# A change to a kernel

A Trainium2 kernel in raw Bass. Each change is traced through the code before it is run; then its result is given, and at the end why.

## The inputs

The reference program's inputs, by name, type and shape:

~~~text
L0_attn_hidden_states: float32 [2, 1024, 256]
L0_attn_Wx: float32 [128, 256]
L0_attn_bx: float32 [128]
L0_attn_Wz: float32 [512, 256]
L0_attn_bz: float32 [512]
L0_attn_conv_w: float32 [512, 1, 4]
L0_attn_conv_b: float32 [512]
L0_attn_WB: float32 [128, 256]
L0_attn_WC: float32 [512, 256]
L0_attn_Wdt_down: float32 [128, 256]
L0_attn_Wdt: float32 [512, 128]
L0_attn_bdt: float32 [512]
L0_attn_A_log: float32 [512, 16]
L0_attn_D: float32 [512]
L0_attn_Wout: float32 [256, 512]
L0_attn_bout: float32 [256]
L0_ffn_gate_kernel: float32 [256, 8]
L0_ffn_w0_kernel: float32 [8, 256, 512]
L0_ffn_w1_kernel: float32 [8, 256, 512]
L0_ffn_wo_kernel: float32 [8, 512, 256]
L0_c: float32 [2, 256]
L0_wmod: float32 [256, 1536]
~~~

## The kernel

This version passes the check below. Parts that the changes do not touch are left out, as marked.

~~~python
from contextlib import ExitStack
import numpy as np
import concourse.bass as bass
from concourse import mybir
F32 = mybir.dt.float32
BF16 = mybir.dt.bfloat16
U32 = mybir.dt.uint32
I32 = mybir.dt.int32
ALU = mybir.AluOpType
ACT = mybir.ActivationFunctionType
AX = mybir.AxisListType
P = 128
NB = 2
L = 1024
DM = 256
DIN = 512
DXB = 128
DS = 16
DC = 4
NE = 8
MLP = 512
T = NB * L
NT = T // P
NTB = L // P
KD = DM // P
CH = DIN // P
HF = 512
BLK = P // DS
NG = NB * CH
GS = NG * DS
# ... lines 31 to 35 left out
RC = 4
HR = 4
PR = 2
SHARED = (2, 6, 10, 14)
# ... lines 40 to 56 stand in the diff
        def sb(name, shape, dt=F32):
# ... lines 58 to 64 stand in the diff
        C_dram = nc.dram_tensor("C_scratch", (NB * DIN, L), F32, kind="Internal").ap()
        PS = ctx.enter_context(nc.psum_tensor("PS", [P, 8, HF], F32))
        x_tok = sb("x_tok", [P, NT, DM])
        hT = sb("hT", [P, KD, T])
        uT = sb("uT", [P, NB * CH, L])
        col = sb("col", [P, NCOL])
        bdt2 = sb("bdt2", [P, CH])
        bx_rows = sb("bx_rows", [P, 1])
        acol = sb("acol", [P, CH, DS])
        negA = sb("negA", [P, NB, CH * DS])
        state_rows = sb("state_rows", [P, HB * DS])
        ident = sb("ident", [P, P])
# ... lines 77 to 83 stand in the diff
        grow = sb("grow", [P, NB, 4, DM])
        gate_sb = sb("gate_sb", [P, KD, NE])
        wz_sb = sb("wz_sb", [P, KD, DIN])
# ... lines 87 to 95 stand in the diff
        btab = sb("btab", [P, NS])
# ... lines 97 to 102 stand in the diff
        Y = sb("Y", [P, NB * CH * L])
        POOL = 2 * NE * KD * MLP + NT * XW
        pool = sb("pool", [P, POOL])
        def carve(area, size):
            at = [0]
            def take(n, dt=F32):
                words = n if dt is not BF16 else n // 2
                a = area[:, at[0]:at[0] + words]
                at[0] += words
                assert at[0] <= size, at[0]
                return a if dt is F32 else a.bitcast(dt)
            return take
        take = carve(Y, NB * CH * L)
# ... lines 116 to 127 left out
        take = carve(pool, POOL)
# ... lines 129 to 143 left out
        take = carve(pool, POOL)
# ... lines 145 to 152 left out
        take = carve(pool, POOL)
        w0_sb = take(NE * KD * MLP).rearrange("p (e k n) -> p e k n", e=NE, k=KD)
        w1_sb = take(NE * KD * MLP).rearrange("p (e k n) -> p e k n", e=NE, k=KD)
        h2row = take(NT * XW).rearrange("p (t n) -> p t n", t=NT)
        take = carve(hT[:, :, :].rearrange("p k n -> p (k n)"), KD * T)
# ... lines 158 to 161 left out
        idx2 = take(NT * 2).rearrange("p (q i t) -> p q i t", q=NQ, i=2)
        lgt = take(NT * NE).rearrange("p (t n) -> p t n", t=NT)
        oh = take(2 * NT * NE).rearrange("p (q i t n) -> p q i t n", q=NQ, i=2, t=TQ)
        ohp = take(2 * NT * NE).rearrange("p (q i t n) -> p q i t n", q=NQ, i=2, t=TQ)
        ohs = take(NT * NE, BF16).rearrange("p (t n) -> p t n", t=NT)
        sums = take(NQ * NE, BF16).rearrange("p (q n) -> p q n", q=NQ)
        gsum = take(NQ * NE).rearrange("p (q n) -> p q n", q=NQ)
# ... lines 169 to 171 left out
        e_rows = take(NE)
        place = take(NT * NE).rearrange("p (t n) -> p t n", t=NT)
        posf = take(2 * NT).rearrange("p (q i t) -> p q i t", q=NQ, i=2)
        cnt = take(NE)
# ... lines 176 to 183 stand in the diff
        xgT = take(2 * KD * P).rearrange("p (r k n) -> p r k n", r=2, k=KD)
        sil = take(2 * MLP).rearrange("p (r n) -> p r n", r=2)
        inter = take(2 * MLP).rearrange("p (r n) -> p r n", r=2)
        intT = take(2 * MLP).rearrange("p (r k n) -> p r k n", r=2, k=KM)
        yo = take(2 * DM).rearrange("p (r n) -> p r n", r=2)
        gsel = take(2 * DM).rearrange("p (r n) -> p r n", r=2)
        x_in, small_in, w_in, sels_in = [sem(f"x_in{q}") for q in range(4)], sem("small_in"), sem("w_in"), sem("sels_in")
        cT_in, ident_in, wmod_col_in, wmod_row_in, wa_in, wC_in = (sem(n) for n in ("cT_in", "ident_in", "wmod_col_in", "wmod_row_in", "wa_in", "wC_in"))
        silu_c, mod_mm, mod_step, rows_out, grow_in = (sem(n) for n in ("silu_c", "mod_mm", "mod_step", "rows_out", "grow_in"))
        col_done, zero_done, nhalf_done = sem("col_done"), sem("zero_done"), sem("nhalf_done")
        acol_mm, acol_turned, acol_out, acol_in = (sem(n) for n in ("acol_mm", "acol_turned", "acol_out", "acol_in"))
        stat_done, aggr_done, rstd_done = sem("stat_done"), sem("aggr_done"), sem("rstd_done")
        xn_done, turned, h_done = sem("xn_done"), sem("turned"), sem("h_done")
        six_mm, six_copied, x_mm, dt_mm, C_mm, C_copied = (sem(n) for n in ("six_mm", "six_copied", "x_mm", "dt_mm", "C_mm", "C_copied"))
        bx_in, heads_done, conv_by_done, w_conv_mm, w_conv_done = (
            sem(n) for n in ("bx_in", "heads_done", "conv_by_done", "w_conv_mm", "w_conv_done"))
        xpad_done, u_done, conv_mm, taps_in = sem("xpad_done"), sem("u_done"), sem("conv_mm"), [sem("taps_in0"), sem("taps_in1")]
        sp_abs, sp_exp, sp_w, sp_ln, sp_k, sp_sub, sp_min = (
            sem(n) for n in ("sp_abs", "sp_exp", "sp_w", "sp_ln", "sp_k", "sp_sub", "sp_min"))
        dt_free, delta_done, du_done = sem("dt_free"), sem("delta_done"), sem("du_done")
        B_hi, B_rest, B_mid, B_lo = (sem(n) for n in ("B_hi", "B_rest", "B_mid", "B_lo"))
        B_out, C_out = sem("B_out"), [sem("C_out0"), sem("C_out1")]
        a_over, b_over, c_over, passed = sem("a_over"), sem("b_over"), sem("c_over"), sem("passed")
        sel_done, stk_free = sem("sel_done"), sem("stk_free")
        stk_in, crep_in = [sem("stk_in0"), sem("stk_in1")], [sem(f"crep_in{h}") for h in range(RC)]
# ... lines 209 to 215 stand in the diff
            sem(n) for n in ("o_mm", "x2_step", "stat2_done", "aggr2_done", "rstd2_done", "centred"))
# ... lines 217 to 227 stand in the diff
            return sum(j < k for j in SHARED)
        def pair(bank):
            return PS[:, bank:bank + 2, :].rearrange("p a n -> p (a n)")
        x_dram = x.rearrange("(t p) n -> p t n", p=P)
# ... lines 232 to 234 left out
        def _(sp):
            wmod_rows = wmod.rearrange("(k p) n -> p k n", p=P)
            def x_rows(q):
                sp.dma_start(x_tok[:, 4 * q:4 * q + 4, :], x_dram[:, 4 * q:4 * q + 4, :]).then_inc(x_in[q], 16)
# ... lines 239 to 255 left out
            for r in range(2):
                sp.sem_inc(C_out[r], 16)
                sp.sem_inc(taps_in[r], 16)
            sp.sem_inc(B_out, 16 * CH)
# ... lines 260 to 264 left out
            sp.dma_start(grow[:, :, :, :].rearrange("p b i n -> p (b i n)"),
                         rows_dram.rearrange("b n -> (b n)").unsqueeze(0).broadcast_to([P, NB * 4 * DM])).then_inc(grow_in, 16)
            with sp.Fori(0, NB) as b:
                def C_to_dram(c):
                    sp.wait_ge(C_copied, b * CH + (c + 2))
                    sp.dma_start(C_dram[bass.ds(b * DIN + c * P, P), :], C_st[:, c % 2, :]).then_inc(C_out[c % 2], 16)
# ... lines 271 to 279 left out
                for c in range(CH):
                    sp.dma_start(B_dram[bass.ds(b * CH + c, 1)].rearrange("g a i n -> i (g a) n"),
                                 B_parts[32 * c:32 * c + 32, :, :]).then_inc(B_out, 16)
                for c in range(CH):
# ... lines 284 to 297 stand in the diff
                             B_dram[bass.ds(g2 * 2 + r, 1)].rearrange("g a i n -> (g a i) n")).then_inc(stk_in[r], 16)
            def C_of(g2, last):
                for r in range(2):
                    for k in range(DS):
                        sp.wait_ge(prod_done, g2 * (2 * DS) + (r * DS + k + 1))
# ... lines 303 to 310 stand in the diff
            B_of(0, 0)
            with sp.Fori(0, NG // 2 - 1) as g2:
                C_of(g2, False)
            C_of(NG // 2 - 1, True)
            sp.wait_ge(b_over, 4)
# ... lines 316 to 345 stand in the diff
            pe.wait_ge(silu_c, 1)
            for j in range(2 * KD):
                for k in range(KD):
                    m = pe.matmul(PS[:, 0, NB * j:NB * j + NB], wmod_sb[:, k, P * j:P * j + P], sc[:, k, :],
# ... lines 350 to 353 left out
            pe.transpose(PS[0:DIN // BLK, 1, 0:P], col[:, AL:NCOL], ident[:, :]).then_inc(acol_mm, 1)
            pe.wait_ge(conv_by_done, 1)
            for c in range(CH):
                m = pe.transpose(PS[:, 2, P * c:P * c + P], conv_by[:, c, :], ident[:, :])
# ... lines 358 to 377 left out
            pe.sem_inc(C_copied, 1)
            pe.sem_inc(dt_free, 1)
            pe.sem_inc(u_done, 2)
            pe.sem_inc(conv_mm, 2)
# ... lines 382 to 435 left out
            pe.sem_inc(sz_done, 2)
            with pe.Fori(0, NB) as b:
                for c in range(CH):
                    pe.wait_ge(sz_done, b * CH + (c + 1))
# ... lines 440 to 444 left out
            pe.sem_inc(dbu_done, 1)
            pe.sem_inc(yev_done, 1)
            def front(g2, r, k):
# ... lines 448 to 458 left out
                if k == DS - 1:
                    pe.wait_ge(brep_mm, n)
                    pe.sem_inc(stk_free, 1)
# ... lines 462 to 484 left out
            with pe.Fori(0, NG // 2 - 1) as g2:
                blocks_of(g2, False)
            blocks_of(NG // 2 - 1, True)
            pe.drain().then_inc(b_over, 1)
            pe.wait_ge(b_over, 4)
            pe.wait_ge(folded, 2)
            def outward_y(t):
# ... lines 492 to 501 stand in the diff
                pe.wait_ge(h2_rows, t + 1)
                if t >= 2:
                    pe.wait_ge(h2_done, t - 1)
                for k in range(KD):
                    m = pe.transpose(PS[:, 4 + t % 2, P * k:P * k + P], h2row[:, t, P * k:P * k + P], ident[:, :])
                m.then_inc(h2_mm, 1)
            def logits(t):
# ... lines 509 to 512 left out
                for k in range(KD):
                    m = pe.matmul(PS[:, 6 + q % 2, NE * i:NE * i + NE], h2s[:, t % 2, k, :], gate_sb[:, k, :],
                                  start=k == 0, stop=k == KD - 1)
                m.then_inc(g_mm, 1)
            def ranks(q):
                pe.wait_ge(picked, q + 1)
                for i in range(TQ + (q == NQ - 1)):
                    to = PS[:, 6 + q % 2, P + NE * i:P + NE * i + NE]
                    parts = [(ones, ohs[:, TQ * q + j, :]) for j in range(i)]
                    if q:
                        parts.append((ones, sums[:, q, :]))
                    if i < TQ:
                        parts.append((tri, ohs[:, TQ * q + i, :]))
# ... lines 526 to 536 stand in the diff
                        turn_h2(t)
                    if stage < NQ - 1:
# ... lines 539 to 544 stand in the diff
                pe.wait_ge(xT_done, s2 * 2 + (r + 1))
                for k in range(KD):
                    m = pe.transpose(PS[:, 0, P * k:P * k + P], xg[:, r, P * k:P * k + P], ident[:, :])
                m.then_inc(xT_mm, 1)
            def expert_of(s2, r):
                return pe.value_load(etab[0:1, bass.ds(s2 * 2 + r, 1)], min_val=0, max_val=NE - 1)
# ... lines 551 to 573 left out
            pe.wait_ge(c_over, 3)
            pe.wait_ge(w01_in, 16 * 2 * NE)
            pe.wait_ge(wo_in, 16 * NE)
            pe.sem_inc(xT_done, 1)
            pe.sem_inc(inter_done, 2)
            pe.sem_inc(iT_done, 1)
            pe.sem_inc(yo_done, 2)
# ... lines 581 to 599 left out
        def _(act):
# ... lines 601 to 603 left out
            act.dma_start(tri_f[:, :], consts[:, CTRI:CTRI + P]).then_inc(small_in, 16)
            act.dma_start(iota8[:, :], consts[:, CI8:CI8 + NE]).then_inc(small_in, 16)
            act.dma_start(iota_s[:, :], consts[:, CIS:CIS + NS]).then_inc(small_in, 16)
# ... lines 607 to 616 left out
            act.activation(w_conv, PS[:, 2, :].rearrange("p (c m) -> p c m", c=CH), ACT.Copy).then_inc(w_conv_done, 1)
# ... lines 618 to 667 left out
            for b in range(NB):
                act.activation(negA[:, b, :], acol[:, :, :].rearrange("p c s -> p (c s)"), ACT.Exp).then_inc(col_done, 1)
# ... lines 670 to 676 left out
            with act.Fori(0, NB) as b:
                for c in range(CH):
                    act.wait_ge(z_mm, b * CH + (c + 1))
                    act.activation(szT[:, bass.ds(b * CH + c, 1), :], pair(2 * (c % 2)), ACT.Silu,
                                   bias=col[:, BZ + c:BZ + c + 1]).then_inc(sz_done, 1)
            act.drain().then_inc(a_over, 1)
            act.wait_ge(a_over, 4)
            act.sem_inc(scan_done, 2)
            decay = negA[:, :, :].rearrange("p b n -> p (b n)")
            def decays(g2, r, k):
                n = r * DS + k
                act.wait_ge(scan_done, g2 * (2 * DS) + (n + 1))
                act.activation(pair(2 * (k % 2)).unsqueeze(1),
                               delta[:, bass.ds(g2 * 2 + r, 1), :], ACT.Exp,
                               scale=decay[:, bass.ds(g2 * (2 * DS) + n, 1)]).then_inc(exp_done, 1)
            def spread_B(g2, r, k):
                act.wait_ge(brep_mm, g2 * (2 * DS) + (r * DS + k + 1))
                act.activation(spread[:, :], pair(4), ACT.Copy).then_inc(spread_in, 1)
            def leave(g2, r):
                act.wait_ge(ysum_done, g2 * (2 * DS) + ((r + 1) * DS + RC))
                act.sem_inc(passed, 1)
                act.activation(uT[:, bass.ds(g2 * 2 + r, 1), :], pair(6).unsqueeze(1),
                               ACT.Copy).then_inc(yev_done, 1)
            def skip(g2, r):
                chunk = uT[:, bass.ds(g2 * 2 + r, 1), :]
                act.wait_ge(du_done, g2 * 2 + (r + 1))
                act.activation(chunk, chunk, ACT.Copy, scale=Dcol[:, bass.ds(g2 * 2 + r, 1)]).then_inc(ud_done, 1)
# ... lines 704 to 718 left out
            def take_h2(t):
# ... lines 720 to 722 left out
                act.activation(h2s[:, t % 2], PS[:, 4 + t % 2, 0:DM].rearrange("p (k n) -> p k n", k=KD), ACT.Copy).then_inc(h2_done, 1)
            def gap_exp(q):
                tiles = slice(TQ * q, TQ * q + TQ)
                act.wait_ge(gap_done, q + 1)
                act.activation(w12[:, 1, tiles], w12[:, 0, tiles], ACT.Exp).then_inc(ex_done, 1)
# ... lines 728 to 734 left out
            act.drain().then_inc(c_over, 1)
            def take_rows(s2, r):
                act.wait_ge(xT_mm, s2 * 2 + (r + 1))
# ... lines 738 to 740 left out
            def silu_h(s2, r):
                act.wait_ge(h0_mm, s2 * 2 + (r + 1))
                act.wait_ge(inter_done, s2 * 2 + (r + 1))
                act.activation(sil[:, r, :], PS[:, 2 + 2 * r, :], ACT.Silu).then_inc(sil_done, 1)
            act.wait_ge(c_over, 3)
            act.sem_inc(h01_mm, 2)
# ... lines 747 to 757 left out
        def _(dve):
            dve.wait_ge(ident_in, 16)
            dve.tensor_reduce(heads, ident[:, :].rearrange("p (h i s) -> p h s i", h=HB, s=DS), AX.X, ALU.add).then_inc(heads_done, 1)
            def measured_x(q):
                dve.wait_ge(x_in[q], 16)
                for t in range(4 * q, 4 * q + 4):
                    dve.bn_stats(stat[:, t, :], x_tok[:, t, :]).then_inc(stat_done, 1)
# ... lines 765 to 768 left out
            def normal_x(b):
                dve.wait_ge(rstd_done, b * 2 + 2)
                for j in range(2):
                    if b:
                        dve.wait_ge(turned, (b - 1) * 2 + (j + 1))
                    for t in range(4):
                        at = b * NTB + (4 * j + t)
                        dve.tensor_scalar(xn[:, j, t, :], x_tok[:, at, :], mv[:, at, 0:1],
                                          rstd[:, at:at + 1], ALU.subtract, ALU.mult).then_inc(xn_done, 1)
# ... lines 778 to 780 left out
            dve.tensor_tensor(conv_by.rearrange("p c (k r) -> p (c k) r", k=DC),
                              heads.rearrange("p h s -> p (h s)").unsqueeze(1).broadcast_to([P, CH * DC, HB * DS]),
                              col[:, CW:CW + CH * DC].unsqueeze(2).broadcast_to([P, CH * DC, HB * DS]), ALU.mult).then_inc(conv_by_done, 1)
# ... lines 784 to 786 left out
            dve.tensor_copy(aturn.rearrange("n (k s) -> n k s", k=BLK),
                            PS[0:DIN // BLK, 1, 0:P].rearrange("n (s k) -> n k s", k=BLK)).then_inc(acol_turned, 1)
            dve.wait_ge(mod_mm, 1)
            dve.tensor_copy(modc[:, :, :], PS[:, 0, 0:2 * KD * NB].rearrange("p (j b) -> p j b", b=NB)).then_inc(mod_step, 1)
            dve.wait_ge(mod_step, 1)
            dve.tensor_scalar(modc[:, KD:2 * KD, :], modc[:, KD:2 * KD, :], 1.0, None, ALU.add).then_inc(mod_step, 1)
# ... lines 793 to 797 left out
            dve.tensor_copy(mod_rows[:, 3, :], PS[0:NB, 3, DM:2 * DM]).then_inc(mod_step, 1)
            dve.tensor_copy(mod_rows[:, 0, :], PS[0:NB, 3, 0:DM]).then_inc(mod_step, 1)
            dve.tensor_copy(mod_rows[:, 1, :], PS[0:NB, 1, DM:2 * DM]).then_inc(mod_step, 1)
            dve.tensor_scalar(mod_rows[:, 2, :], PS[0:NB, 1, 0:DM], 1.0, None, ALU.add).then_inc(mod_step, 1)
            normal_x(1)
            dve.wait_ge(mod_step, 6)
            gates = mod_rows[:, 0:2, :].rearrange("p i n -> p (i n)")
            dve.tensor_scalar(gate_tmp[:, 0], gates, 0.0, 2.0, ALU.is_ge, ALU.mult).then_inc(mod_step, 1)
            dve.scalar_tensor_tensor(gate_tmp[:, 1], gates, -1.0, gates, ALU.mult, ALU.max).then_inc(mod_step, 1)
            dve.wait_ge(mod_step, 8)
# ... lines 808 to 820 stand in the diff
            dve.tensor_scalar(bdt2[:, :], col[:, BDT:BDT + CH], 2.0, None, ALU.mult).then_inc(zero_done, 1)
            dve.sem_inc(sp_min, 2)
            with dve.Fori(0, NB) as b:
                def one_plus(c):
                    dve.wait_ge(sp_exp, b * CH + (c + 1))
                    dve.tensor_scalar(spw[:, c % 2, :], spa[:, c % 2, :], 1.0, None, ALU.add).then_inc(sp_w, 1)
                def rounding(c):
                    dve.wait_ge(sp_ln, b * CH + (c + 1))
                    dve.scalar_tensor_tensor(spw[:, c % 2, :], spw[:, c % 2, :], -1.0, spa[:, c % 2, :],
                                             ALU.add, ALU.subtract).then_inc(sp_k, 1)
                def delta_of(c):
                    dve.wait_ge(sp_k, b * CH + (c + 1))
                    dve.tensor_tensor(spl[:, c % 2, :], spl[:, c % 2, :], spw[:, c % 2, :], ALU.subtract).then_inc(sp_sub, 1)
# ... lines 834 to 838 left out
                    dve.tensor_tensor(chunk, spl[:, c % 2:c % 2 + 1, :], chunk, ALU.add).then_inc(delta_done, 1)
# ... lines 840 to 848 left out
                dve.tensor_tensor(B_st, B_st, B_parts[:, 0, :], ALU.subtract).then_inc(B_rest, 1)
                one_plus(1)
                dve.wait_ge(B_mid, b + 1)
                dve.tensor_tensor(B_parts[:, 2, :], B_st, B_parts[:, 1, :], ALU.subtract).then_inc(B_lo, 1)
# ... lines 853 to 867 left out
            dve.tensor_scalar(negA[:, :, :], negA[:, :, :], -1.0, None, ALU.mult).then_inc(col_done, 1)
# ... lines 869 to 871 left out
            dve.tensor_tensor(wout0[:, :, :], wout_sb[:, :, :], ga[0].broadcast_to([P, CH, DM]), ALU.mult).then_inc(folded, 1)
            dve.wait_ge(folded, 1)
            dve.tensor_tensor(wout_sb[:, :, :], wout_sb[:, :, :], ga[1].broadcast_to([P, CH, DM]), ALU.mult).then_inc(folded, 1)
            dve.wait_ge(folded, 2)
            for b in range(NB):
                mine = x_tok[:, NTB * b:NTB * b + NTB, :]
                dve.tensor_tensor(grow[:, b, 0, :], grow[:, b, 0, :], row, ALU.mult).then_inc(bout_done, 1)
                dve.wait_ge(bout_done, 2 * b + 1)
                dve.tensor_tensor(mine, mine, ga[b].broadcast_to([P, NTB, DM]), ALU.add).then_inc(bout_done, 1)
            dve.drain().then_inc(a_over, 1)
            dve.wait_ge(a_over, 4)
            def drive(g2, r, k):
# ... lines 884 to 888 left out
                dve.tensor_tensor(dbu[:, owned_to(k) % 2, :], pair(4), du[:, r, :], ALU.mult).then_inc(dbu_done, 1)
            def scan(g2, r, k):
# ... lines 891 to 899 left out
                dve.tensor_tensor_scan(hst[:, k % HR, :], pair(2 * (k % 2)), driven, 0.0,
                                       ALU.mult, ALU.add).then_inc(scan_done, 1)
# ... lines 902 to 911 left out
            with dve.Fori(0, NG // 2 - 1) as g2:
                driven_of(g2, False)
            driven_of(NG // 2 - 1, True)
            dve.drain().then_inc(b_over, 1)
            dve.wait_ge(b_over, 4)
            route = [0]
            def step(ins):
                ins.then_inc(route_step, 1)
                route[0] += 1
# ... lines 921 to 932 stand in the diff
            def gathered(t):
                dve.wait_ge(stat2_done, t + 1)
                dve.bn_aggr(mv[:, t, :], stat[:, t, :]).then_inc(aggr2_done, 1)
            def centre(t):
# ... lines 937 to 939 left out
                dve.scalar_tensor_tensor(x2n[:, t % TQ, :], x_tok[:, t, :], mv[:, t, 0:1], grow[:, t // NTB, 2, :],
                                         ALU.subtract, ALU.mult).then_inc(centred, 1)
            def h2_of(t):
                dve.wait_ge(centred, t + 1)
                dve.wait_ge(rstd2_done, 2 * (t // TQ) + 2)
                dve.scalar_tensor_tensor(h2row[:, t, 0:DM], x2n[:, t % TQ, :], rstd[:, t:t + 1], grow[:, t // NTB, 3, :],
                                         ALU.mult, ALU.add).then_inc(h2_rows, 1)
            def pick(q):
                tiles = slice(TQ * q, TQ * q + TQ)
# ... lines 949 to 956 left out
                dve.tensor_tensor(w12[:, 0, tiles], top8[:, tiles, 1], top8[:, tiles, 0], ALU.subtract).then_inc(gap_done, 1)
# ... lines 958 to 963 left out
                step(dve.tensor_tensor(ohs[:, tiles, :], oh[:, q, 0], oh[:, q, 1], ALU.add))
                settled()
                dve.sem_inc(picked, 1)
                if q < NQ - 1:
                    step(dve.tensor_reduce(gsum[:, q, :], ohs[:, tiles, :].rearrange("p t n -> p n t"), AX.X, ALU.add))
                    settled()
                    if q:
                        step(dve.tensor_tensor(sums[:, q + 1, :], sums[:, q, :], gsum[:, q, :], ALU.add))
                    else:
                        step(dve.tensor_copy(sums[:, q + 1, :], gsum[:, q, :]))
            def weights(q):
# ... lines 975 to 987 stand in the diff
                step(dve.tensor_tensor(place[:, tiles, :], PS[:, 6 + q % 2, P:P + TQ * NE].rearrange("p (t n) -> p t n", n=NE),
                                       e_rows.unsqueeze(1).broadcast_to([P, TQ, NE]), ALU.add))
                settled()
                dve.sem_inc(rank_read, 1)
                step(dve.tensor_tensor(ohp[:, q], oh[:, q], place[:, tiles, :].unsqueeze(1).broadcast_to([P, 2, TQ, NE]), ALU.mult))
# ... lines 993 to 999 stand in the diff
                dve.tensor_tensor(uT[:, c, :], uT[:, c, :], szT[:, c, :], ALU.mult).then_inc(gated, 1)
            for stage in range(NQ + 3):
                if stage < NQ:
                    first = TQ * stage
                    if stage == 0:
                        gate_y(CH)
                    added_y(first)
                    if stage == 0:
                        gate_y(CH + 1)
                    added_y(first + 1)
                    if stage == 0:
# ... lines 1011 to 1024 left out
                if 0 <= stage - 1 < NQ:
                    first = TQ * (stage - 1)
# ... lines 1027 to 1030 left out
                if 0 <= stage - 2 < NQ:
                    pick(stage - 2)
                if stage >= NQ + 1:
                    weights(stage - 3)
                    place_of(stage - 3)
            step(dve.tensor_copy(cnt, PS[:, 6 + (NQ - 1) % 2, P + TQ * NE:P + TQ * NE + NE]))
            settled()
            step(dve.tensor_scalar(cnti, cnt, float(P - 1), None, ALU.add))
            settled()
            step(dve.tensor_scalar(cnti, cnti, 7, None, ALU.arith_shift_right))
            settled()
# ... lines 1042 to 1048 stand in the diff
            settled()
            step(dve.tensor_reduce(ef[:, :], reach.rearrange("p j s -> p s j"), AX.X, ALU.add))
            settled()
# ... lines 1052 to 1062 stand in the diff
                dve.wait_ge(h01_mm, s2 * 2 + (r + 3))
                dve.wait_ge(iT_mm, s2 * 2 + (r + 1))
                dve.tensor_tensor(inter[:, r, :], sil[:, r, :], PS[:, 3 + 2 * r, :], ALU.mult).then_inc(inter_done, 1)
            def take_inter(s2, r):
                dve.wait_ge(iT_mm, s2 * 2 + (r + 3))
                dve.wait_ge(oe_mm, s2 * 2 + (r + 1))
                dve.tensor_copy(intT[:, r].rearrange("p k n -> p (k n)"), PS[:, 1, :]).then_inc(iT_done, 1)
# ... lines 1070 to 1084 stand in the diff
                dve.wait_ge(gsel_done, s2 * 2 + (r + 1))
                dve.wait_ge(oe_mm, s2 * 2 + (r + 3))
                dve.wait_ge(yo_free, s2 * 2 + (r + 1))
                dve.scalar_tensor_tensor(yo[:, r, :], PS[:, 6 + r, 0:DM], wtab[:, slot], gsel[:, r, :],
                                         ALU.mult, ALU.mult).then_inc(yo_done, 1)
            dve.tensor_tensor(grow[:, 1, 1, :], grow[:, 1, 1, :], grow[:, 0, 1, :], ALU.subtract).then_inc(regated, 1)
            dve.wait_ge(c_over, 3)
            dve.wait_ge(regated, 1)
            dve.sem_inc(iT_mm, 2)
            dve.sem_inc(oe_mm, 2)
# ... lines 1095 to 1113 left out
        def _(gp):
            gp.memset(nhalf[:, :], -0.5).then_inc(nhalf_done, 1)
            gp.wait_ge(nhalf_done, 1)
            for b in range(NB):
                half = slice(NTB * b, NTB * b + NTB)
                gp.wait_ge(aggr_done, NTB * b + NTB)
                gp.tensor_scalar(rstd[:, half], mv[:, half, 1], EPS, None, ALU.add).then_inc(rstd_done, 1)
# ... lines 1121 to 1124 left out
            def times_u(g2, r):
                gp.tensor_tensor(du[:, r:r + 1, :], delta[:, bass.ds(g2 * 2 + r, 1), :], uT[:, bass.ds(g2 * 2 + r, 1), :],
                                 ALU.mult).then_inc(du_done, 1)
            def weigh(g2, r, k):
# ... lines 1129 to 1132 left out
                gp.tensor_tensor(prod[:, k % PR, :], hst[:, k % HR, :], crep[:, k % RC, :], ALU.mult).then_inc(prod_done, 1)
            def gate_y(g2, r):
                chunk = bass.ds(g2 * 2 + r, 1)
                gp.wait_ge(yev_done, g2 * 2 + (r + 2))
                gp.sem_inc(passed, 1)
                gp.tensor_tensor(uT[:, chunk, :], uT[:, chunk, :], szT[:, chunk, :], ALU.mult).then_inc(gated, 1)
# ... lines 1139 to 1149 left out
            def share(g2, r, k):
                gp.wait_ge(du_done, g2 * 2 + (r + 1))
                gp.wait_ge(spread_in, g2 * (2 * len(SHARED)) + (r * len(SHARED) + shared_to(k) + 1))
                gp.tensor_tensor(spread[:, :], spread[:, :], du[:, r, :], ALU.mult).then_inc(shared_done, 1)
            gp.sem_inc(ysum_done, RC)
            times_u(0, 0)
            weighed_of(0, False, False)
            with gp.Fori(1, CH // 2 + 1) as g2:
                weighed_of(g2, False, True)
# ... lines 1159 to 1190 stand in the diff
                    gp.sem_inc(yo_free, 1)
# ... lines 1192 to 1197 stand in the diff
    import concourse.bacc as _bacc
    from concourse import mybir as _mybir
    from concourse.bass_utils import run_bass_kernel_spmd as _run
    a = {k[3:]: _np.asarray(v) for k, v in inputs.items()}
    at = {k.replace("attn_", ""): v for k, v in a.items()}
# ... lines 1203 to 1205 left out
    def repeated(v):
        v = v.reshape(DXB // DS, 1, DS, -1)
        return _np.broadcast_to(v, (DXB // DS, DIN // DXB, DS, v.shape[-1])).reshape(DIN, -1)
# ... lines 1209 to 1239 left out
~~~

## The check

Each version is built for the chip and then run in the instruction-level simulator with its race detector on. The run must end, and the outputs must be finite and agree with the reference within bounds. A version can fail by a data race, a semaphore race, a deadlock, NaN or inf, wrong values, a read of memory that it has not written, or a refusal by the build. The simulator fills memory that was never written with NaN and refuses most reads of bytes that still belong to an earlier tile.

## Change 1, to the kernel above

~~~diff
--- before.py
+++ after.py
@@ -40,17 +40,14 @@
 OWN = DS - len(SHARED)
 NS = (2 * T - NE) // P + NE
 EPS = 1e-5
-XW = DM + 5
+XW = DM + 4
 BX, CB, BDT, DD, BZ, CW, AL = 0, CH, 2 * CH, 3 * CH, 4 * CH, 5 * CH, 5 * CH + CH * DC
 NCOL = AL + DIN // BLK
 CI8, CIS, CYW, CTRI = P, P + NE, P + NE + NS, P + NE + NS + 2 * P - BLK
 SPAIRS = (NS - 3) // 2
-XR = NE * T + 8 * P
-ZS = 2
-NZ = XR // (ZS * P)
 NQ = 4
 TQ = NT // NQ
-assert NS % 2 and XR % (ZS * P) == 0 and NZ >= NG * 8
+assert NS % 2 and NE * NT == P
 def adaln_mamba_moe(nc, x, cols, rows, consts, sels, cT, wmod, wx, wz, wB, wC, wdd, wdt, wout, gate, w0, w1, wo, out):
     ctx = ExitStack()
     with ctx:
@@ -58,7 +55,7 @@
             return ctx.enter_context(nc.sbuf_tensor(name, shape, dt))
         def sem(name):
             return ctx.enter_context(nc.semaphore(name))
-        xs_dram = nc.dram_tensor("expert_in_scratch", (XR, XW), F32, kind="Internal").ap()
+        h2_dram = nc.dram_tensor("expert_in_scratch", (T, XW), F32, kind="Internal").ap()
         rows_dram = nc.dram_tensor("mod_rows_scratch", (NB, 4 * DM), F32, kind="Internal").ap()
         B_dram = nc.dram_tensor("B_parts_scratch", (NG, PARTS, 32, L), BF16, kind="Internal").ap()
         A_dram = nc.dram_tensor("A_scratch", (DIN, DS), F32, kind="Internal").ap()
@@ -77,7 +74,6 @@
         iota8 = sb("iota8", [P, NE])
         iota_s = sb("iota_s", [P, NS])
         tri_f = sb("tri_f", [P, P])
-        zrow = sb("zrow", [P, ZS * XW])
         since = sb("since", [P, 1])
         Dcol = sb("Dcol", [P, NB * CH])
         modc = sb("modc", [P, 2 * KD, NB])
@@ -87,9 +83,9 @@
         wout_sb = sb("wout_sb", [P, CH, DM])
         wout0 = sb("wout0", [P, CH, DM])
         w12 = sb("w12", [P, 4, NT])
-        posu = sb("posu", [P, 2, NT], U32)
+        from_end = sb("from_end", [P, NT])
         etab = sb("etab", [P, NS], I32)
-        rtab = sb("rtab", [P, NS], I32)
+        gtab = sb("gtab", [P, NS], U32)
         ef = sb("ef", [P, NS])
         wsel = sb("wsel", [P, NS])
         wtab = sb("wtab", [P, NS])
@@ -97,6 +93,7 @@
         ptab = sb("ptab", [P, NS], U32)
         nhalf = sb("nhalf", [P, NT])
         spread = sb("spread", [P, L])
+        by_place1 = sb("by_place1", [P, TQ, P])
         stat = sb("stat", [P, NT, 6])
         mv = sb("mv", [P, NT, 2])
         rstd = sb("rstd", [P, NT])
@@ -176,8 +173,17 @@
         cnti = take(NE, I32)
         off = take(NE)
         fall = take(NE)
+        from_row = take(NS)
+        token_by = negA[:, :, :].rearrange("p b n -> p (b n)")
         reach = take((NE - 1) * NS).rearrange("p (j s) -> p j s", s=NS)
-        rf = take(NS)
+        slot_at = take(NS)
+        by_place0 = take(TQ * P).rearrange("p (t n) -> p t n", t=TQ)
+        iota128 = take(P)
+        places = take(2 * 2 * TQ, I32).rearrange("p (w i t) -> p w i t", w=2, i=2)
+        place_f = take(2 * 2 * TQ).rearrange("p (w i t) -> p w i t", w=2, i=2)
+        pos_i = take(2 * TQ, I32).rearrange("p (i t) -> p i t", i=2)
+        by_place = (by_place0, by_place1)
+        by_row = spread[:, :].rearrange("p (i t n) -> p i t n", i=2, t=TQ)
         wo_sb = Y[:, :].rearrange("p (e k n) -> p e k n", e=NE, k=KM)
         take = carve(uT[:, :, :].rearrange("p c n -> p (c n)"), NB * CH * L)
         xg = take(2 * XW).rearrange("p (r n) -> p r n", r=2)
@@ -209,7 +215,7 @@
         brep_mm, exp_done, dbu_done, ud_done = sem("brep_mm"), sem("exp_done"), sem("dbu_done"), sem("ud_done")
         spread_in, shared_done = sem("spread_in"), sem("shared_done")
         scan_done, prod_done, ysum_done, yev_done = sem("scan_done"), sem("prod_done"), sem("ysum_done"), sem("yev_done")
-        d_done, zero_rows, xs_zeroed, z_mm, sz_done = (sem(n) for n in ("d_done", "zero_rows", "xs_zeroed", "z_mm", "sz_done"))
+        d_done, since_done, z_mm, sz_done = (sem(n) for n in ("d_done", "since_done", "z_mm", "sz_done"))
         folded, gated, bout_done = (sem(n) for n in ("folded", "gated", "bout_done"))
         regated = sem("regated")
         o_mm, x2_step, stat2_done, aggr2_done, rstd2_done, centred = (
@@ -217,11 +223,11 @@
         h2_rows, h2_mm, h2_done, g_mm = (sem(n) for n in ("h2_rows", "h2_mm", "h2_done", "g_mm"))
         route_step, gap_done, ex_done, max_done, index_done, picked, rank_mm, rank_read, count_mm = (
             sem(n) for n in ("route_step", "gap_done", "ex_done", "max_done", "index_done", "picked", "rank_mm", "rank_read", "count_mm"))
-        w01_in, wo_in, sent, xg_in = sem("w01_in"), sem("wo_in"), sem("sent"), [sem("xg_in0"), sem("xg_in1")]
+        w01_in, wo_in, weighted, h2_out, xg_in = sem("w01_in"), sem("wo_in"), sem("weighted"), sem("h2_out"), [sem("xg_in0"), sem("xg_in1")]
         xT_mm, xT_done, h0_mm, h01_mm, sil_done, inter_done = (sem(n) for n in ("xT_mm", "xT_done", "h0_mm", "h01_mm", "sil_done", "inter_done"))
         iT_mm, iT_done, oe_mm, yo_done = (sem(n) for n in ("iT_mm", "iT_done", "oe_mm", "yo_done"))
         x2_out, noted, meta_done, gsel_done, yo_free, added = (sem(n) for n in ("x2_out", "noted", "meta_done", "gsel_done", "yo_free", "added"))
-        placed = sem("placed")
+        placed, place_mm, turned_back, token_mm = (sem(n) for n in ("placed", "place_mm", "turned_back", "token_mm"))
         def owned_to(k):
             return k - shared_to(k)
         def shared_to(k):
@@ -284,14 +290,8 @@
                     C_to_dram(c)
             for landed, n in [(B_out, CH * (1 + NB) - 1)] + [(o, NB * CH // 2) for o in C_out]:
                 sp.wait_ge(landed, 16 * (1 + n))
-            def zeros(i):
-                sp.dma_start(xs_dram[bass.ds(i * (ZS * P), ZS * P), :].rearrange("(n p) c -> p n c", p=P),
-                             zrow[:, :].rearrange("p (n c) -> p n c", c=XW)).then_inc(xs_zeroed, 16)
             sp.wait_ge(a_over, 4)
             sp.sem_inc(stk_free, 1)
-            sp.wait_ge(zero_rows, 4)
-            for i in range(NG * 8, NZ):
-                zeros(i)
             sp.sem_inc(prod_done, RC)
             def B_of(g2, r):
                 sp.dma_start(stk[0:PARTS * 32, r, :],
@@ -303,8 +303,6 @@
                         sp.dma_start(crep[:, k % RC, :],
                                      C_dram.rearrange("(h s) n -> h s n", s=DS)[bass.ds((g2 * 2 + r) * HC, HC), k, :]
                                      .unsqueeze(1).broadcast_to([HC, DS, L])).then_inc(crep_in[k % RC], 16)
-                        if k % 2 == 0:
-                            zeros((g2 * 2 + r) * 8 + k // 2)
                         if k == DS // 2 and not (last and r == 1):
                             sp.wait_ge(stk_free, g2 * 2 + (r + 1))
                             B_of(g2 + r, 1 - r)
@@ -316,30 +314,22 @@
             for dst, src in ((w0_sb, w0), (w1_sb, w1)):
                 for e in range(NE):
                     sp.dma_start(dst[:, e], src[e].rearrange("(k p) n -> p k n", p=P)).then_inc(w01_in, 16)
-            for q in range(NQ):
+            sp.wait_ge(gated, CH * NB)
+            for e in range(NE):
+                sp.dma_start(wo_sb[:, e], wo[e].rearrange("(k p) n -> p k n", p=P)).then_inc(wo_in, 16)
+            def x2_to_out(q):
                 tiles = slice(TQ * q, TQ * q + TQ)
                 sp.wait_ge(x2_step, TQ * q + TQ)
                 sp.dma_start(out_dram[:, tiles, :], x_tok[:, tiles, :]).then_inc(x2_out, 16)
-            sp.wait_ge(c_over, 3)
-            for e in range(NE):
-                sp.dma_start(wo_sb[:, e], wo[e].rearrange("(k p) n -> p k n", p=P)).then_inc(wo_in, 16)
-            sp.wait_ge(sent, 16 * 2 * NT)
-            def row_of(slot):
-                return sp.value_load(rtab[0:1, bass.ds(slot, 1)], min_val=0, max_val=XR - P)
-            def rows_in(first, r):
-                sp.dma_start(xg[:, r, :], xs_dram[bass.ds(first, P), :]).then_inc(xg_in[r], 16)
-            rows_in(row_of(0), 0)
-            rows_in(row_of(1), 1)
-            with sp.Fori(0, SPAIRS) as s2:
-                for r in range(2):
-                    first = row_of(s2 * 2 + (r + 2))
-                    sp.wait_ge(xT_mm, s2 * 2 + (r + 1))
-                    sp.sem_inc(passed, 1)
-                    sp.wait_ge(meta_done, s2 * 8 + 4 * (r + 1))
-                    rows_in(first, r)
-            sp.wait_ge(xT_mm, NS - 2)
-            sp.wait_ge(meta_done, 4 * (NS - 2))
-            rows_in(row_of(NS - 1), 0)
+            def h2_to_dram(q):
+                tiles = slice(TQ * q, TQ * q + TQ)
+                sp.wait_ge(weighted, q + 1)
+                sp.dma_start(h2_dram.rearrange("(t p) c -> p t c", p=P)[:, tiles, :], h2row[:, tiles, :]).then_inc(h2_out, 16)
+            sp.wait_ge(noted, 1)
+            for q in range(NQ):
+                x2_to_out(q)
+            for q in range(NQ):
+                h2_to_dram(q)
         @block.tensor
         def _(pe):
             pe.wait_ge(wmod_col_in, 16)
@@ -492,10 +482,10 @@
                 b, at = t // NTB, t % NTB * P
                 if t == NTB:
                     pe.wait_ge(gated, CH * NB)
-                if t >= 4:
-                    pe.wait_ge(x2_step, t - 3)
+                if t >= 3:
+                    pe.wait_ge(x2_step, t - 2)
                 for k in range(CH):
-                    m = pe.matmul(PS[:, t % 4, 0:DM], uT[:, b * CH + k, at:at + P], (wout0, wout_sb)[b][:, k, :],
+                    m = pe.matmul(PS[:, t % 3, 0:DM], uT[:, b * CH + k, at:at + P], (wout0, wout_sb)[b][:, k, :],
                                   start=k == 0, stop=k == CH - 1)
                 m.then_inc(o_mm, 1)
             def turn_h2(t):
@@ -526,11 +516,19 @@
                     for n, (w, rhs) in enumerate(parts):
                         m = pe.matmul(to, w, rhs, start=n == 0, stop=n == len(parts) - 1)
                 m.then_inc(rank_mm, 1)
+            def tokens_by_place(q):
+                pe.wait_ge(placed, q + 1)
+                for i in range(2):
+                    for j in range(TQ):
+                        m = pe.matmul(PS[:, 3, 0:P], by_place[i][:, j, :], by_row[:, i, j, :],
+                                      start=q == 0 and i == 0 and j == 0, stop=q == NQ - 1 and i == 1 and j == TQ - 1)
+                m.then_inc(place_mm, 1)
             for t in range(TQ):
                 outward_y(t)
             for stage in range(NQ + 3):
                 if 0 <= stage - 3 < NQ:
                     ranks(stage - 3)
+                    tokens_by_place(stage - 3)
                 for i in range(TQ):
                     t = TQ * (stage - 1) + i
                     if 0 <= t < NT:
@@ -539,6 +537,8 @@
                         outward_y(TQ * (stage + 1) + i)
                     if 0 <= t < NT:
                         logits(t)
+            pe.wait_ge(turned_back, 2)
+            pe.matmul(PS[:, 6 + NQ % 2, 0:NS], token_by, slot_at, start=True, stop=True).then_inc(token_mm, 1)
             pe.drain().then_inc(c_over, 1)
             def turn(s2, r):
                 pe.wait_ge(xg_in[r], s2 * 16 + 16)
@@ -808,13 +808,9 @@
             dve.tensor_scalar(gate_tmp[:, 1], gate_tmp[:, 1], 0.25, None, ALU.max).then_inc(mod_step, 1)
             dve.wait_ge(mod_step, 9)
             dve.scalar_tensor_tensor(gates, gate_tmp[:, 0], -1.0, gate_tmp[:, 1], ALU.add, ALU.mult).then_inc(mod_step, 1)
-            dve.memset(zrow[:, :], 0.0).then_inc(zero_rows, 1)
-            dve.tensor_reduce(since[:, :], tri_f[:, :], AX.X, ALU.add).then_inc(zero_rows, 1)
-            dve.wait_ge(zero_rows, 2)
-            dve.tensor_scalar(zrow[:, :].rearrange("p (n c) -> p n c", c=XW)[:, :, DM],
-                              since[:, :].broadcast_to([P, ZS]), float(1 - P), None, ALU.add).then_inc(zero_rows, 1)
-            dve.wait_ge(zero_rows, 3)
-            dve.tensor_scalar(since[:, :], since[:, :], float(T + 1 - P), None, ALU.add).then_inc(zero_rows, 1)
+            dve.tensor_reduce(since[:, :], tri_f[:, :], AX.X, ALU.add).then_inc(since_done, 1)
+            dve.wait_ge(since_done, 1)
+            dve.tensor_scalar(since[:, :], since[:, :], float(T + 1 - P), None, ALU.add).then_inc(since_done, 1)
             for b in range(NB):
                 dve.tensor_copy(Dcol[:, CH * b:CH * b + CH], col[:, DD:DD + CH]).then_inc(d_done, 1)
             dve.memset(x_pad[:, 0:DC - 1], 0.0).then_inc(zero_done, 1)
@@ -921,12 +917,15 @@
             def settled():
                 dve.wait_ge(route_step, route[0])
             step(dve.tensor_copy(tri, tri_f[:, :]))
+            step(dve.tensor_scalar(from_row, iota_s[:, :], -1.0, float(T), ALU.mult, ALU.add))
+            step(dve.scalar_tensor_tensor(iota128.rearrange("p (a n) -> p a n", n=NE), iota_s[:, 0:NT].unsqueeze(2).broadcast_to([P, NT, NE]),
+                                          float(NE), iota8[:, :].unsqueeze(1).broadcast_to([P, NT, NE]), ALU.mult, ALU.add))
             step(dve.memset(ones, 1.0))
             step(dve.memset(onef, 1.0))
             step(dve.tensor_scalar(e_rows, iota8[:, :], float(T), None, ALU.mult))
             def added_y(t):
                 dve.wait_ge(o_mm, t + 1)
-                dve.tensor_tensor(x_tok[:, t, :], PS[:, t % 4, 0:DM], x_tok[:, t, :], ALU.add).then_inc(x2_step, 1)
+                dve.tensor_tensor(x_tok[:, t, :], PS[:, t % 3, 0:DM], x_tok[:, t, :], ALU.add).then_inc(x2_step, 1)
             def measured(t):
                 dve.wait_ge(x2_step, t + 1)
                 dve.bn_stats(stat[:, t, :], x_tok[:, t, :]).then_inc(stat2_done, 1)
@@ -975,13 +974,15 @@
                 tiles = slice(TQ * q, TQ * q + TQ)
                 dve.wait_ge(ex_done, q + 1)
                 step(dve.tensor_scalar(w12[:, 2, tiles], w12[:, 1, tiles], 1.0, None, ALU.add))
-                step(dve.tensor_copy(h2row[:, tiles, DM + 2], idx2[:, q, 0, :]))
+                step(dve.tensor_copy(h2row[:, tiles, DM + 1], idx2[:, q, 0, :]))
                 settled()
                 step(dve.reciprocal(w12[:, 2, tiles], w12[:, 2, tiles]))
                 settled()
-                step(dve.tensor_tensor(h2row[:, tiles, DM + 4], w12[:, 1, tiles], w12[:, 2, tiles], ALU.mult))
-                settled()
-                step(dve.tensor_tensor(h2row[:, tiles, DM + 3], w12[:, 2, tiles], h2row[:, tiles, DM + 4], ALU.subtract))
+                step(dve.tensor_tensor(h2row[:, tiles, DM + 3], w12[:, 1, tiles], w12[:, 2, tiles], ALU.mult))
+                settled()
+                step(dve.tensor_tensor(h2row[:, tiles, DM + 2], w12[:, 2, tiles], h2row[:, tiles, DM + 3], ALU.subtract))
+                settled()
+                dve.sem_inc(weighted, 1)
             def place_of(q):
                 tiles = slice(TQ * q, TQ * q + TQ)
                 dve.wait_ge(rank_mm, q + 1)
@@ -993,7 +994,22 @@
                 settled()
                 step(dve.tensor_reduce(posf[:, q], ohp[:, q], AX.X, ALU.add))
                 settled()
-                step(dve.tensor_copy(posu[:, :, tiles], posf[:, q]))
+                step(dve.tensor_copy(pos_i, posf[:, q]))
+                settled()
+                step(dve.tensor_scalar(places[:, 0], pos_i, 7, None, ALU.arith_shift_right))
+                step(dve.tensor_scalar(places[:, 1], pos_i, P - 1, None, ALU.bitwise_and))
+                settled()
+                step(dve.tensor_copy(place_f, places))
+                settled()
+                if q:
+                    dve.wait_ge(place_mm, q)
+                else:
+                    dve.wait_ge(noted, 2)
+                for i in range(2):
+                    for j in range(TQ):
+                        step(dve.tensor_scalar(by_place[i][:, j, :], iota128, place_f[:, 0, i, j:j + 1],
+                                               from_end[:, TQ * q + j:TQ * q + j + 1], ALU.is_equal, ALU.mult))
+                        step(dve.tensor_scalar(by_row[:, i, j, :], iota128, place_f[:, 1, i, j:j + 1], None, ALU.is_equal))
                 settled()
                 dve.sem_inc(placed, 1)
             def gate_y(c):
@@ -1042,7 +1058,7 @@
             step(dve.tensor_copy(cnt, cnti))
             settled()
             step(dve.tensor_tensor_scan(off, onef, cnt, 0.0, ALU.mult, ALU.add))
-            step(dve.tensor_scalar(fall, cnt, float(-P), float(T), ALU.mult, ALU.add))
+            step(dve.tensor_scalar(fall, cnt, float(-NT), None, ALU.add))
             settled()
             step(dve.tensor_tensor(reach, iota_s[:, :].unsqueeze(1).broadcast_to([P, NE - 1, NS]),
                                    off[:, 0:NE - 1].unsqueeze(2).broadcast_to([P, NE - 1, NS]), ALU.is_ge))
@@ -1052,11 +1068,17 @@
             step(dve.tensor_copy(etab[:, :], ef[:, :]))
             step(dve.tensor_tensor(reach, reach, fall[:, 0:NE - 1].unsqueeze(2).broadcast_to([P, NE - 1, NS]), ALU.mult))
             settled()
-            step(dve.tensor_reduce(rf, reach.rearrange("p j s -> p s j"), AX.X, ALU.add))
+            step(dve.tensor_reduce(slot_at, reach.rearrange("p j s -> p s j"), AX.X, ALU.add))
             settled()
-            step(dve.scalar_tensor_tensor(rf, iota_s[:, :], float(P), rf, ALU.mult, ALU.add))
+            step(dve.tensor_tensor(slot_at, slot_at, from_row, ALU.add))
             settled()
-            step(dve.tensor_copy(rtab[:, :], rf))
+            dve.tensor_scalar(slot_at, slot_at, since[:, :], None, ALU.is_equal).then_inc(turned_back, 1)
+            dve.wait_ge(place_mm, NQ)
+            dve.tensor_copy(token_by, PS[:, 3, 0:P]).then_inc(turned_back, 1)
+            dve.wait_ge(token_mm, 1)
+            step(dve.tensor_scalar(ptab[:, :], PS[:, 6 + NQ % 2, 0:NS], -1.0, float(T), ALU.mult, ALU.add))
+            settled()
+            step(dve.tensor_scalar(gtab[:, :], ptab[:, :], float(T - 1), None, ALU.min))
             dve.drain().then_inc(c_over, 1)
             def gate_h(s2, r):
                 dve.wait_ge(sil_done, s2 * 2 + (r + 1))
@@ -1070,15 +1092,14 @@
             def noted_of(s2, r):
                 slot = bass.ds(s2 * 2 + r, 1)
                 dve.wait_ge(xg_in[r], s2 * 16 + 16)
-                dve.tensor_scalar(wsel[:, slot], xg[:, r, DM + 2:DM + 3], ef[:, slot], xg[:, r, DM + 3:DM + 4],
+                dve.tensor_scalar(wsel[:, slot], xg[:, r, DM + 1:DM + 2], ef[:, slot], xg[:, r, DM + 2:DM + 3],
                                   ALU.is_equal, ALU.mult).then_inc(meta_done, 1)
-                dve.tensor_copy(btab[:, slot], xg[:, r, DM + 1:DM + 2]).then_inc(meta_done, 1)
-                dve.tensor_scalar(ptab[:, slot], xg[:, r, DM:DM + 1], -1.0, float(T), ALU.mult, ALU.add).then_inc(meta_done, 1)
-                dve.wait_ge(meta_done, s2 * 8 + (4 * r + 1))
-                dve.tensor_tensor(wtab[:, slot], wsel[:, slot], xg[:, r, DM + 4:DM + 5], ALU.add).then_inc(meta_done, 1)
+                dve.tensor_copy(btab[:, slot], xg[:, r, DM:DM + 1]).then_inc(meta_done, 1)
+                dve.wait_ge(meta_done, s2 * 6 + (3 * r + 1))
+                dve.tensor_tensor(wtab[:, slot], wsel[:, slot], xg[:, r, DM + 3:DM + 4], ALU.add).then_inc(meta_done, 1)
             def leave(s2, r):
                 slot = bass.ds(s2 * 2 + r, 1)
-                dve.wait_ge(meta_done, s2 * 8 + 4 * (r + 1))
+                dve.wait_ge(meta_done, s2 * 6 + 3 * (r + 1))
                 dve.wait_ge(yo_done, s2 * 2 + (r + 1))
                 dve.scalar_tensor_tensor(gsel[:, r, :], grow[:, 1, 1, :], btab[:, slot], grow[:, 0, 1, :],
                                          ALU.mult, ALU.add).then_inc(gsel_done, 1)
@@ -1159,32 +1180,23 @@
             weighed_of(NG // 2 - 1, True, False)
             gp.drain().then_inc(b_over, 1)
             gp.wait_ge(b_over, 4)
-            gp.memset(h2row[:, 0:NTB, DM + 1], 0.0)
-            gp.memset(h2row[:, NTB:NT, DM + 1], 1.0).then_inc(noted, 1)
-            gp.tensor_scalar(h2row[:, :, DM], iota_s[:, 0:NT], float(-P), since[:, :], ALU.mult, ALU.add).then_inc(noted, 1)
+            gp.memset(h2row[:, 0:NTB, DM], 0.0)
+            gp.memset(h2row[:, NTB:NT, DM], 1.0).then_inc(noted, 1)
+            gp.tensor_scalar(from_end[:, :], iota_s[:, 0:NT], float(-P), since[:, :], ALU.mult, ALU.add).then_inc(noted, 1)
             def rstd_of(q):
                 tiles = slice(TQ * q, TQ * q + TQ)
                 gp.wait_ge(aggr2_done, TQ * q + TQ)
                 gp.tensor_scalar(rstd[:, tiles], mv[:, tiles, 1], EPS, None, ALU.add).then_inc(rstd2_done, 1)
                 gp.wait_ge(rstd2_done, 2 * q + 1)
                 gp.tensor_tensor(rstd[:, tiles], rstd[:, tiles], nhalf[:, tiles], ALU.pow).then_inc(rstd2_done, 1)
-            def send(q):
-                gp.wait_ge(placed, q + 1)
-                for t in range(TQ * q, TQ * q + TQ):
-                    for i in range(2):
-                        gp.indirect_dma_start(out=xs_dram, out_offset=bass.IndirectOffsetOnAxis(ap=posu[:, i, t:t + 1], axis=0),
-                                              in_=h2row[:, t, :], in_offset=None).then_inc(sent, 16)
-            for q in range(NQ - 1):
-                rstd_of(q)
-            gp.wait_ge(noted, 2)
-            gp.wait_ge(xs_zeroed, 16 * NZ)
-            send(0)
-            rstd_of(NQ - 1)
-            for q in range(1, NQ):
-                send(q)
-            gp.wait_ge(x2_out, 16 * 4)
-            gp.sem_inc(yo_free, 2)
-            for slot in range(NS):
+            def rows_of(slot):
+                gp.indirect_dma_start(out=xg[:, slot % 2, :], out_offset=None, in_=h2_dram,
+                                      in_offset=bass.IndirectOffsetOnAxis(ap=gtab[:, slot:slot + 1], axis=0)).then_inc(xg_in[slot % 2], 16)
+            def refill(slot):
+                gp.wait_ge(xT_mm, slot - 1)
+                gp.wait_ge(meta_done, 3 * (slot - 1))
+                rows_of(slot)
+            def leave(slot):
                 gp.wait_ge(yo_done, 2 + slot + 1)
                 if slot:
                     gp.wait_ge(added, 16 * slot)
@@ -1192,6 +1204,19 @@
                 gp.indirect_dma_start(out=out, out_offset=bass.IndirectOffsetOnAxis(ap=ptab[:, slot:slot + 1], axis=0),
                                       in_=yo[:, slot % 2, :], in_offset=None, bounds_check=T - 1, oob_is_err=False,
                                       compute_op=ALU.add).then_inc(added, 16)
+            for q in range(NQ):
+                rstd_of(q)
+            gp.wait_ge(c_over, 3)
+            gp.wait_ge(h2_out, 16 * NQ)
+            rows_of(0)
+            rows_of(1)
+            gp.wait_ge(x2_out, 16 * NQ)
+            gp.sem_inc(yo_free, 2)
+            refill(2)
+            for slot in range(NS):
+                if slot + 3 < NS:
+                    refill(slot + 3)
+                leave(slot)
             gp.wait_ge(added, 16 * NS)
 def kernel(**inputs):
     import numpy as _np
~~~

### Trace

1. Diff inventory.
 - Constants: XW 261→260; XR, ZS and NZ go. NS=39, SPAIRS=18, NE*NT=128.
 - Buffers: `xs_dram` becomes `h2_dram` (2048×260). zrow, posu, rtab and rf go. from_end, gtab, by_place1 and several hT carvings arrive. `token_by` views negA, `by_row` views spread.
 - Semaphores: since_done, weighted, h2_out, place_mm, turned_back and token_mm are new; zero_rows, xs_zeroed and sent go.
 - SP: zero fills and sorted-row loads go; the `wo` load moves to `gated`; h2 is stored to DRAM.
 - PE: outward_y uses banks 0–2; bank 3 accumulates tokens_by_place; bank 6 takes the final matmul.
 - DVE: place tables, slot_at, ptab, gtab; metadata is three increments per slot.
 - Pool: scatter becomes a gather by gtab.

2. Space. zrow (2088 B) and posu (128 B) go, pool loses 64 B; from_end (64 B) and by_place1 (2048 B) come. Total falls. The pool limit drops from 20560 to 20544 words; two of its carvings are left out, so nothing is claimed from them. hT holds 4096 words: printed takes from idx2 on come to about 1970 words, new ones included (by_place0 512, iota128 128, reach 273). Lines 158-161 and 169-171 are hidden; x2n (1024) and h2s (512) plus small tables leave room.

3. Do the aliases still hold live data? negA is 2·64=128 words; its last reader is ACT `decays`, before `b_over`, and DVE writes token_by after `dve.wait_ge(b_over, 4)`. spread is 1024 = 2·4·128 words; its users, `spread_B` and `share` among them, belong to the scan phase, closed by the same wait.

4. Arithmetic of the tables. The old padding `sum + 1 - P` had to give tokens at or past T, so tri_f is strict with row sum P-1-p, and since = T-p. from_end = T-p-128t = T-token. pos = e·2048+rank, so `>>7` gives e·16+rank/128 in 0..127 and `& 127` the row. The matmul puts from_end at [block,row].
 Slot side: fall = cnt-16, from_row = T-s, so slot_at = T-(s+Σ(16-cnt_j)) = T-block. The old start s·128+Σ(2048-128·cnt_j) is the same block times 128. `is_equal` to since[n]=T-n selects n=block. Output [row, slot] is from_end or 0, so ptab = token or T. T is skipped by `bounds_check=T - 1`, and gtab clamps it to 2047, a written row. A surplus block above 127 matches nothing and also gives T. Sums have one nonzero term of at most 2048, so fp32 holds them.

5. Are DVE operands legal and ready? `places` shifts and masks I32 into I32, the form cnti already uses for the shift. place_f and from_end are both fp32 [P,1] scalars, meeting the Trainium skill's VectorE rule that two pointer scalars share a dtype. Each producer is followed by `settled()`. from_end comes from Pool: q=0 executes `dve.wait_ge(noted, 2)`. For q=1..3, `dve.wait_ge(place_mm, q)` keeps by_place and by_row until PE has read them.

6. PSUM. outward_y now waits `x2_step, t - 2`: t=3 reuses bank 0 and needs x2_step≥1, so added_y(0) is finished; t=15 needs 13, tile 12. Bank 3 is free of outward_y. The first matmul alone has start (q=0,i=0,j=0); 32 matmuls share the group and no other group enters bank 3, which matters because the Trainium skill's PSUM page says a first matmul clears bits of the whole bank. DVE reads it after place_mm=4. The final product uses bank 6+0=6; cnt sits in bank 7, and place_of(2)'s read of bank 6 precedes turned_back=2 on DVE. Expert matmuls reuse banks 3 and 6 only after c_over=3.

7. Does PE stalling on `placed` make a cycle? PE stage s waits for place_of(s-3) before turn_h2 of tiles 4(s-1)... DVE stage s needs o_mm for tiles 4s..4s+3, issued in PE stage s-1; pick(s-2) needs logits from PE stage s-1; place_of needs rank_mm, issued just before the stall. In PE stage s-1, outward_y(4s+3) needs added_y(4s), first in DVE stage s, and DVE stage s-1 needs nothing later from PE than the ranks and tokens at that stage's head. Stage 3 and 4 calls of place_of are in left-out lines. For stages 5 and 6 the printed order holds. No cycle is found.

8. Tail: DVE raises turned_back 1 (slot_at), 2 (token_by); PE multiplies, raises token_mm; DVE then forms ptab, `settled()`, gtab and drains into c_over. Nothing there waits on Pool or SP.

9. Early `wo` load. It overwrites all of Y (8·4·256 = 8192 words). Is szT still read? DVE gate_y reads szT in this phase; since w0/w1 and h2row overwrite the whole pool, szT fits Y. Pool supplies four `gated`, DVE four, and `sp.wait_ge(gated, CH * NB)` needs all eight. The c-phase tables are in hT, negA, spread or buffers of their own, not in Y.

10. h2 store. The flag column: the first memset has no increment, and SP waits `noted, 1` from the second. Could the first be unfinished? The skill says each Pool core starts N+1 after its share of N and completion needs all eight, so the second's completion covers the first. Columns 0:256: h2_rows passes through PE and the logits to pick before weights. Columns 257–259: `settled()` precedes `dve.sem_inc(weighted, 1)`. Reads use 257, 258, 259 and flag 256: consistent.

11. Gather. Pool waits c_over 3 (gtab, and uT under xg released) and h2_out 64, the full count. refill(2) needs xT_mm≥1 and meta_done≥3, i.e. slot 0 consumed; refill(3) needs 2 and 6; refill(38) needs 37 and 111. noted_of waits 6·s2+3r+1 for wsel, its own first increment. Each xg_in lane has one DMA in flight.
 Deadlock question: refill(slot+3) precedes leave(slot) and needs noted_of(slot+1). yo_free then stands at slot+1 (2 at slot 0), enough for yo 0..slot; noted_of(slot+1) precedes its own leave. For slot=20, 21 permits cover yo 0..20. The last refill is at slot 35; 36..38 only leave. x2_out must reach 64 before accumulation.

12. Weighing. No fault follows from the printed lines. Remaining doubt is the hidden carvings and hidden stages 3 and 4. The riskiest new access is the gather refill into xg, closed by `gp.wait_ge(meta_done, 3 * (slot - 1))` with its xT_mm wait. The forecast is a pass.

Verdict before the run: it passes the check (chance of passing: 79 in 100).

### Result

The version passed the check.

## Why change 1 passed

A near version failed with a data race:

~~~text
PsumBankConflict: PSUM bank conflict (core 0): DVE READ(PS) and the earlier PE WRITE(PS) both use PSUM bank 0, partitions 0-31, and nothing orders them: the earlier instruction is PE instruction #725 and engine DVE is only synchronized with PE instructions through #717.
Prior Instruction I-1475 :  PE Matmult out=[dt.float32@PS_set:[[4096, 128], [1, 256]]] in=[dt.float32@wout0_set+768:[[1024, 128], [1, 256]], dt.float32@uT_set+3840:[[8192, 128], [1, 128]]] start_tensor_calc=False stop_tensor_calc=True tile_size=(128, 128) tile_position=(0, 0)  update:S[o_mm]++1
[cut]
~~~

From that version to this one:

~~~diff
--- before.py
+++ after.py
@@ -926,5 +926,5 @@
             def added_y(t):
                 dve.wait_ge(o_mm, t + 1)
-                dve.tensor_tensor(x_tok[:, t, :], PS[:, t % 4, 0:DM], x_tok[:, t, :], ALU.add).then_inc(x2_step, 1)
+                dve.tensor_tensor(x_tok[:, t, :], PS[:, t % 3, 0:DM], x_tok[:, t, :], ALU.add).then_inc(x2_step, 1)
             def measured(t):
                 dve.wait_ge(x2_step, t + 1)
~~~

The easiest place to break was the move of the output product from four PSUM banks to three. PE now writes `PS[:, t % 3, 0:DM]` under `pe.wait_ge(x2_step, t - 2)`. That wait protects a bank only if DVE reads the same one, and `PS[:, t % 3, 0:DM], x_tok[:, t, :], ALU.add` in `added_y` does.

The near version differs only there, reading `t % 4`. Its message names PE instruction #725 with operands `wout0_set+768` (k=3) and `uT_set+3840` (3·1024+768), which is the last matmul of tile 6, into bank 0. DVE was synchronized only through #717, eight matmuls earlier, so the last of tile 4. The reader is therefore likely `added_y(4)`, reading bank 0 where tile 4 had gone to bank 1. Tile 6 waits for x2_step≥4, which covers `added_y(0)` to `added_y(3)` but not `added_y(4)`.

In the passing version tile 6 reuses bank 0 after `added_y(3)`, its real reader, and tile 4 is read from bank 1. The deciding rule is in the message and agrees with the Trainium skill's PSUM page: two engines must not use one bank and quadrant unordered. That page describes a hardware error and wrong reads; the near version on a chip is not run.

The trace in hindsight. The forecast was right. Step 6 decided it: the waits for t=3 and t=15 recount correctly. It names `added_y(0)` as the reader but never quotes the bank that `added_y` reads, which is the one index the near version got wrong.

Step 2 is false in "come to about 1970 words": the printed takes sum to 2015. With x2n (1024) and h2s (512), if carved there, that is 3551 of 4096, so its conclusion stands.

Step 2 (hidden carvings), step 7 (`place_of` at stages 3 and 4) and step 9 (part of the `gated` count, szT's place) rested on left-out lines. The pass settles those doubts in the simulator for this build and input.

To carry over. When a PSUM ring changes length, check that the writer's bank index, the reader's bank index and the reuse wait all use the new length, by running the first tile that wraps through both engines.
